# A change to a kernel

A Trainium2 kernel in raw Bass. Each change is traced through the code before it is run; then its result is given, and at the end why.

## The inputs

From the reference program:

~~~python
kernel_name = 'mk_gnn_ffn_d1_gnn_r8_7a94a8'
_drawn_inputs = setup_inputs
def setup_inputs(seed: int=0):
    np.random.seed(seed)
    _w = jnp.asarray
    def _rec_inputs():
        import jax
        import jax.numpy as jnp
        _gk = jax.random.key(seed)
        x = -0.0003713 + 1 * jax.random.normal(jax.random.fold_in(_gk, 1), (6250, 256), jnp.float32)
        src = jax.random.randint(jax.random.fold_in(_gk, 2), (100000,), 0, 6250, jnp.int32)
        dst = jnp.minimum((6250 * jax.random.uniform(jax.random.fold_in(_gk, 3), (100000,)) ** 2.0).astype(jnp.int32), 49999)
        _o = jnp.argsort(dst, stable=True)
        src = src[_o]
        dst = dst[_o]
        return (x, src, dst)
    x, src, dst = _rec_inputs()
    def _L0_gnn_setup():
        import jax, jax.numpy as jnp
        import numpy as np
        N, E, D_IN, D_OUT = (6250, 200000, 256, 256)
        key = jax.random.key(seed)
        k1, k2, k3, k4, k5, k6 = jax.random.split(key, 6)
        x = jax.random.normal(k1, (N, D_IN), dtype=jnp.float32)
        edge_index = jax.random.randint(k2, (2, E), 0, N, dtype=jnp.int64)
        s = 1.0 / np.sqrt(D_IN)
        W1 = jax.random.uniform(k3, (D_OUT, D_IN), minval=-s, maxval=s, dtype=jnp.float32)
        b1 = jax.random.uniform(k4, (D_OUT,), minval=-s, maxval=s, dtype=jnp.float32)
        W2 = jax.random.uniform(k5, (D_OUT, D_IN), minval=-s, maxval=s, dtype=jnp.float32)
        b2 = jax.random.uniform(k6, (D_OUT,), minval=-s, maxval=s, dtype=jnp.float32)
        return {'x': x, 'W1': W1, 'b1': b1, 'W2': W2, 'b2': b2, 'edge_index': edge_index}
    _L0_gnn_all = _L0_gnn_setup()
    _L0_gnn_in = {k: v for k, v in _L0_gnn_all.items() if k in ('W1', 'b1', 'W2', 'b2')}
    del _L0_gnn_all
    def _L0_ffn_setup():
        import jax, jax.numpy as jnp
        import numpy as np
        B, S, D, H, E, K = (8, 1024, 256, 1024, 8, 2)
        key = jax.random.key(seed)
        ks = jax.random.split(key, 7)
        s_in = 1.0 / np.sqrt(D)
        s_hid = 1.0 / np.sqrt(H)
        return {'x': jax.random.normal(ks[0], (B, S, D), dtype=jnp.float32), 'Wg': jax.random.uniform(ks[1], (E, D), jnp.float32, -s_in, s_in), 'bg': jax.random.uniform(ks[2], (E,), jnp.float32, -s_in, s_in), 'W1': jax.random.uniform(ks[3], (E, H, D), jnp.float32, -s_in, s_in), 'b1': jax.random.uniform(ks[4], (E, H), jnp.float32, -s_in, s_in), 'W2': jax.random.uniform(ks[5], (E, D, H), jnp.float32, -s_hid, s_hid), 'b2': jax.random.uniform(ks[6], (E, D), jnp.float32, -s_hid, s_hid)}
    _L0_ffn_all = _L0_ffn_setup()
    _L0_ffn_in = {k: v for k, v in _L0_ffn_all.items() if k in ('Wg', 'bg', 'W1', 'b1', 'W2', 'b2')}
    del _L0_ffn_all
    return {'x': x, 'src': src, 'dst': dst, 'L0_gnn_W1': _L0_gnn_in['W1'], 'L0_gnn_b1': _L0_gnn_in['b1'], 'L0_gnn_W2': _L0_gnn_in['W2'], 'L0_gnn_b2': _L0_gnn_in['b2'], 'L0_ffn_Wg': _L0_ffn_in['Wg'], 'L0_ffn_bg': _L0_ffn_in['bg'], 'L0_ffn_W1': _L0_ffn_in['W1'], 'L0_ffn_b1': _L0_ffn_in['b1'], 'L0_ffn_W2': _L0_ffn_in['W2'], 'L0_ffn_b2': _L0_ffn_in['b2']}
def setup_inputs(seed=0):
    import zlib
    import numpy as np
    out = dict(_drawn_inputs(seed))
    spreads = {}
    factors = {'L0_ffn_b1': 6.405, 'L0_ffn_b2': 5.036}
    for name, (base, spread) in spreads.items():
        noise = np.random.default_rng([zlib.crc32(name.encode()), seed]).standard_normal(out[name].shape)
        drawn = base * np.exp(spread * noise) if base else spread * noise
        out[name] = jnp.asarray(drawn.astype(out[name].dtype))
    for name, factor in factors.items():
        out[name] = (out[name] * factor).astype(out[name].dtype)
    return out
~~~

## The kernel

This version passes the check below. Parts that the changes do not touch are left out, as marked.

~~~python
from contextlib import ExitStack
import concourse.bass as bass
from concourse import mybir
ALU = mybir.AluOpType
ACT = mybir.ActivationFunctionType
AX = mybir.AxisListType
F32 = mybir.dt.float32
F16 = mybir.dt.float16
I32 = mybir.dt.int32
ENG = mybir.EngineType
P = 128
N = 6250
D = 256
# ... lines 14 to 19 left out
NT = -(-N // P)
# ... lines 21 to 27 left out
EC = EDGES // EP
COLS = [128, 176, 240, 256]
NG = len(COLS)
COL0 = [sum(COLS[:g]) for g in range(NG + 1)]
HALVES = 2
UNIT = HALVES * P
UNITS = [-(-EP * c // UNIT) for c in COLS]
UNIT0 = [sum(UNITS[:g]) for g in range(NG + 1)]
CH = [HALVES * u for u in UNITS]
SEGS = [-(-(u + NT - 1) // 8) * 8 for u in UNITS]
SEG0 = [sum(SEGS[:g]) for g in range(NG + 1)]
RUN = SEGS[0:NG - 1] + [UNITS[NG - 1] + NT - 1]
ALL = SEG0[NG - 1] + RUN[NG - 1]
CHMAX, UMAX, SMAX = max(CH), max(UNITS), max(SEGS)
COUNTS = 1023
assert SEG0[NG] <= COUNTS
RU = 8
BACK = 4
WIDE = 16
BW = NT + 1
TH = WIDE // 2 * BW
RT = [c // WIDE for c in COLS]
RT0 = [sum(RT[:g]) for g in range(NG + 1)]
OH0 = [2 * a for a in RT0]
PC = 8
BY_ACT = 4
FIRST_PLACED = (33, 50)
PT = [c // PC for c in COLS]
PT0 = [sum(PT[:g]) for g in range(NG + 1)]
OHB = 3
QUAD = 4
SEG_BANKS = (0, 1, 2, 3, 6, 7)
NPS = len(SEG_BANKS)
YB = 12
AHEAD = 10
BY_DVE = 4
LAG = 2
FAR = 4
PB = 3
def parts_of(span):
    a, b = 8 * span // 100, 42 * span // 100
    return (0, a), a + LAG + 1, (a + LAG + 2, b), b + LAG + 1, (b + LAG + 2, span - FAR + LAG)
COUNT, START, RANK, WHERE, PLACE = zip(*(parts_of(n - 16) for n in SEGS[0:NG - 1]))
TABLE = [(r[1] + 6, r[1] + 10, r[1] + 14, n - 15, n - 11, n - 7) for r, n in zip(RANK, SEGS)]
SELF = (4, 118)
PAIRS = -(-NT // 2)
STEPS = 2 * PAIRS + 4
def blocks_of(p):
    return range(2 * p, min(2 * p + 2, NT))
def added_in(t):
    return 2 * (t // 2) + 5
FIRST = UNITS[NG - 1] - 3
DRAIN = FIRST + NT + 18
TINY = 1e-30
assert SELF[1] + 4 <= FIRST
UE = U * E
# ... lines 84 to 103 stand in the diff
    return (n + buckets * (size - 1)) // size
TILES = most_blocks(K * N, E, T)
SLOTS = (TILES + TILES % 2) * T
SC = SLOTS // P
PAIRED = TILES // 2
COLS_E = K * NT
TX = -(-COLS_E // TC)
FB = CHUNK[1]
COLS_A = K * FB
TA = COLS_A // TC
SB = SC - NA
assert NA * T + E * (T - 1) <= COLS_A * P and COLS_A % TC == 0 and NA % 2 == 0 and TT == 1
def scaled_before(g, c):
    return PT0[g] * PC + c - (PC - BY_ACT) * PT[0] if g else c // PC * BY_ACT + c % PC
class Count:
    def __init__(self):
        self.k = 0
    def value(self):
        return self.k
    def up(self):
        self.k += 1
        return self.k
def share(window, total, k):
    a, b = window
    if not a <= k < b:
        return range(0)
    return range(total * (k - a) // (b - a), total * (k - a + 1) // (b - a))
def gnn_moe(nc, x, xt, src, dst, gw1t, gw2t, gb1, gb2, wgt, bg, w1, b1, w2, b2, out):
    ytab = nc.dram_tensor("ytab", [NP, D], F32, kind="Internal").ap()
    xtab = nc.dram_tensor("xtab", [NP + 1, D], F32, kind="Internal").ap()
    ptab = nc.dram_tensor("ptab", [K * NP, 1], F32, kind="Internal").ap()
    xtab_a = nc.dram_tensor("xtab_a", [FB * P + 1, D], F32, kind="Internal").ap()
    ptab_a = nc.dram_tensor("ptab_a", [COLS_A * P, 1], F32, kind="Internal").ap()
    with ExitStack() as ctx:
        def sb(name, shape, dt=F32):
            return ctx.enter_context(nc.sbuf_tensor(name, shape, dt))
        def sem(name):
            return ctx.enter_context(nc.semaphore(name))
        bank = [ctx.enter_context(nc.psum_tensor(f"bank{i}", [P, 512], F32)) for i in range(8)]
        rank_a, rank_b = bank[4:6]
        placed, misc = rank_a, rank_b
        ident = sb("ident", [P, P])
        ones = sb("ones", [P, P])
        before = sb("before", [P, P])
        iota = sb("iota", [P, P + 1])
        iota_c = sb("iota_c", [P, 512], F16)
        zeros = sb("zeros", [P, P], F16)
        ones16 = sb("ones16", [P, P], F16)
        tri16 = sb("tri16", [P, P], F16)
        rem16 = sb("rem16", [P, P], F16)
        lanes16 = sb("lanes16", [P, P], F16)
        down = sb("down", [P, E])
        part = sb("part", [P, 3])
        node = sb("node", [P, NT, D])
        agg = sb("agg", [P, NT * W])
        agg3 = agg[:, :].rearrange("p (t w) -> p t w", w=W)
        xT = agg[:, 0:NT * D].rearrange("p (i k n) -> p i k n", i=NB, k=DK)
        xn = sb("xn", [P, U, D])
        total, less_mean, square = (sb(n, [P, NT]) for n in ("total", "less_mean", "square"))
# ... lines 163 to 171 left out
        arena = sb("arena", [P, ROOM])
# ... lines 173 to 209 left out
        onehot16 = [take16(QUAD * HALVES * P).rearrange("p (k m) -> p k m", m=P) for _ in range(2)]
        onehot = [take(QUAD * HALVES * P).rearrange("p (k h m) -> p k h m", h=HALVES, m=P) for _ in range(2)]
# ... lines 212 to 289 left out
        G = range(NG)
# ... lines 291 to 293 left out
        s_sumx, s_lm, s_lma, s_sqx, s_std, s_rstd = (sem(n) for n in ("summed", "less_mean", "less_mean_by_act", "squared", "std", "rstd"))
# ... lines 295 to 306 left out
        s_ge, s_e1, s_unit, s_e3, s_low, s_rowtab, s_lane, s_e6, s_laneT, s_e8, s_tab = (sem(n) for n in (
# ... lines 308 to 314 left out
        s_h, s_nm2, s_sq2, s_std2, s_xn2, s_tr2, s_xT2 = (sem(n) for n in ("h_ready", "less_mean2", "squared2", "std2", "normed2", "transposed2", "xT2_ready"))
# ... lines 316 to 352 left out
        def _(sp):
# ... lines 354 to 374 left out
            store_y(3)
            sp.dma_start(gb[:, 0], gb1.rearrange("(a n) -> a n", a=1).to_broadcast([P, D])).then_inc(s_w, 16)
            sp.dma_start(gb[:, 1], gb2.rearrange("(a n) -> a n", a=1).to_broadcast([P, D])).then_inc(s_w, 16)
            store_y(4)
            sp.dma_start(gate_w[:, :, :], wgt.rearrange("p (k e) -> p k e", e=E)).then_inc(s_w, 16)
            sp.dma_start(gate_b[:, :], bg.rearrange("(a n) -> a n", a=1).to_broadcast([P, E])).then_inc(s_w, 16)
            store_y(5)
            sp.dma_start(xtab[0:1, :], x[0:1, :]).then_inc(s_w, 16)
            sp.dma_start(xtab_a[0:1, :], x[0:1, :]).then_inc(s_w, 16)
            for j in range(6, -(-NT // 4)):
                store_y(j)
            def free(v):
                g = max(g for g in G if UNIT0[g] <= v)
                k = v - UNIT0[g]
                if k % 16 == 0:
                    sp.wait_ge(s_tab, g + 1)
                    sp.sem_inc(s_pass)
                    done[:] = [n_segs & COUNTS for n_segs in loaded(ENG.SP, until[g % 2], k, min(16, UNITS[g] - k), 2 * SEG0[NG])]
                sp.wait_ge(s_agg, done[k % 16] if k < UNITS[g] - 1 else SEG0[g] + RUN[g])
                sp.sem_inc(s_free)
            done = []
            for v in range(UNIT0[NG]):
                sp.wait_ge(s_row[v % RU], 16 * HALVES * (v // RU + 1))
                sp.sem_inc(s_units)
                if v >= BACK:
                    free(v - BACK)
            def stored_late(blocks):
                for t in blocks:
                    sp.wait_ge(s_xn2, t + 1)
                    sp.dma_start(xt_v[t], xn[:, t % U, :]).then_inc(s_xst[t % U], 16)
            sp.wait_ge(s_h, FREED)
            sp.wait_ge(s_texp, 1)
            def weights(j, b, first):
                e = sp.value_load(texp[0:1, bass.ds(j, 1)], min_val=0, max_val=E - 1)
                new = 1
                if not first:
                    new = e != sp.value_load(texp[0:1, bass.ds(j - 2, 1)], min_val=0, max_val=E - 1)
                    sp.wait_ge(s_fh, (j - 1) * HB)
                    sp.wait_ge(s_fr, (j - 1) * HB)
                    sp.sem_inc(s_pass)
                sp.dma_start(w1b[:, b].rearrange("p k h -> p (k h)"),
                             w1[bass.ds(e, 1)].rearrange("e p n -> (e p) n"), cond=new).then_inc(s_w1[b], 16)
                sp.dma_start(b1b[:, b], b1[bass.ds(e, 1)].rearrange("e p n -> (e p) n"), cond=new).then_inc(s_w1[b], 16)
                if not first:
                    sp.wait_ge(s_fo, j - 1)
                    sp.sem_inc(s_pass)
                sp.dma_start(w2b[:, b].rearrange("p k d -> p (k d)"),
                             w2[bass.ds(e, 1)].rearrange("e p n -> (e p) n"), cond=new).then_inc(s_w2[b], 16)
                sp.dma_start(b2b[:, b], b2[bass.ds(e, 1), :].to_broadcast([P, D]), cond=new).then_inc(s_w2[b], 16)
            for j in range(NA):
                weights(j, j % 2, j < 2)
                if j == 1:
                    stored_late(LATE_BESIDE[0])
                if j == 2:
                    stored_late(LATE_BESIDE[1])
                if j == 3:
# ... lines 431 to 440 stand in the diff
            sp.wait_ge(s_texp, 2)
            sp.sem_inc(s_pass)
            with sp.Fori(NA // 2, PAIRED) as i:
                for b in range(2):
                    weights(i * 2 + b, b, False)
            for j in range(2 * PAIRED, TILES):
                weights(j, j % 2, False)
            for b in range(2):
                sp.wait_ge(s_sc2[b], 16 * TT * ((TILES + 1 - b) // 2))
        @block.gpsimd
        def _(pool):
            def count_up(tile, pattern, start=0, down_lanes=0):
                pool.iota(tile, pattern=pattern, base=start, channel_multiplier=down_lanes,
                          allow_small_or_imprecise_dtypes=True).then_inc(s_const, 1)
            pool.memset(node[:, NT - 1, :], 0.0).then_inc(s_tail0, 1)
            pool.memset(xT[:, NB - 1, :, N - (NB - 1) * U * P:U * P], 0.0).then_inc(s_tail0, 1)
            pool.memset(ones[:, :], 1.0).then_inc(s_const, 1)
            pool.memset(ones16[:, :], 1.0).then_inc(s_const, 1)
            pool.memset(eps[:, :], EPS).then_inc(s_const, 1)
            pool.memset(zeros[:, :], 0.0).then_inc(s_const, 1)
            pool.memset(s0[:, 0:2], 0.0).then_inc(s_const, 1)
            pool.memset(prod0[:, 0:2], 0.0).then_inc(s_const, 1)
            count_up(iota[:, :], [[1, P + 1]])
            count_up(iota_c[:, :], [[1, 512]])
            count_up(lanes16[:, :], [[1, P]], 1)
            count_up(part[:, 0:1], [[1, 1]], 0, 1)
            count_up(part[:, 1:2], [[1, 1]], P, 1)
            count_up(part[:, 2:3], [[1, 1]], 1, 1)
            pool.wait_ge(s_const, 12)
            def triangle(tile, of, op, a, down_lanes):
                pool.affine_select(out=tile, in_=of, compare_op=op, fill=0.0, base=0,
                                   pattern=[[a, P]], channel_multiplier=down_lanes).then_inc(s_const, 1)
            triangle(ident[:, :], ones[:, :], ALU.is_equal, -1, 1)
            triangle(tri16[:, :], ones16[:, :], ALU.is_gt, 1, -1)
            triangle(rem16[:, :], ones16[:, :], ALU.is_ge, -1, 1)
            triangle(before[:, :], ones[:, :], ALU.is_gt, 1, -1)
            count_up(down[:, :], [[-1, E]], E)
            def means(i):
                at = slice(i * U, (i + 1) * U)
                pool.wait_ge(s_sumx, i + 1)
                pool.tensor_scalar(less_mean[:, at], total[:, at], -1.0 / D, None, ALU.mult).then_inc(s_lm, 1)
            def cleared(i):
                at = slice(i * U, (i + 1) * U)
                pool.wait_ge(s_mm, min((i + 1) * U + 1, NT))
                pool.memset(agg3[:, at, 0:D], 0.0).then_inc(s_clear, 1)
                pool.memset(agg3[:, at, D:W], TINY).then_inc(s_clear, 1)
            for i in range(BY_DVE):
                means(i)
            for i in range(NB):
                cleared(i)
            for b in range(3):
                pool.wait_ge(s_yst[b], 16 * (5 if b == 0 else 4))
            pool.memset(rows[:, :, :, D:W], 1.0).then_inc(s_ones, 1)
            for g in G:
                pool.wait_ge(s_rowtab, g + 1)
                for k in range(UNITS[g]):
# ... lines 497 to 505 left out
            pool.wait_ge(s_h, FREED_X)
# ... lines 507 to 561 left out
                    fetch(j + 3, 1 - j % 2, True)
                deliver(j, j % 2, (j + 1) // 2)
                if j + 2 < TILES:
                    fetch_weights(j + 2, j % 2)
        @block.scalar
        def _(act):
            act.wait_ge(s_const, 5)
            def mean(t):
                if t % U == 0:
                    act.wait_ge(s_x[t // U], 16 if t // U < NB - 1 else 32)
                act.activation(junk[U + t % U], row_of(t), ACT.Copy, scale=-1.0 / D, accum_out=less_mean[:, t:t + 1]).then_inc(s_lma, 1)
            def squares(t):
                if t >= BY_DVE * U:
                    act.wait_ge(s_lma, t + 1 - BY_DVE * U)
                elif t % U == 0:
                    act.wait_ge(s_lm, t // U + 1)
                act.activation(junk[t % U], row_of(t), ACT.Square, bias=less_mean[:, t:t + 1], accum_out=square[:, t:t + 1]).then_inc(s_sqx, 1)
            def roots(i):
                act.wait_ge(s_sqx, (i + 1) * U)
                at = slice(i * U, (i + 1) * U)
                act.activation(std[:, at], square[:, at], ACT.Sqrt, bias=eps[:, 0:1], scale=1.0 / D).then_inc(s_std, 1)
            def keep_y(t):
                act.wait_ge(s_mm, t + 1)
                if t >= YB:
                    act.wait_ge(s_yst[t // 4 % 3], 16 * (t // YB))
                if t % U == 0:
                    act.wait_ge(s_rstd, t // U + 1)
                act.activation(ybuf[:, t % YB, :], bank[t % 4][:, 0:D], ACT.Copy, scale=rstd[:, t:t + 1]).then_inc(s_y, 1)
            def spread(t):
                if BY_DVE * U <= t + 2 < NT:
                    mean(t + 2)
                squares(t)
                if t % U == U - 1:
                    roots(t // U)
            def scaled_column(g, c):
                j, u = PT0[g] + c // PC, c % PC
                if u == 0:
                    act.wait_ge(s_q, j + 1)
                    if j >= PB:
                        act.wait_ge(s_pt, j - PB + 1)
                    act.sem_inc(s_pass)
                at = slice(COL0[g] + c, COL0[g] + c + 1)
                act.activation(val[j % PB][0:EP, u, 0, :], ohq[j % PB][0:EP, u, :], ACT.Copy, scale=val1[0:EP, at]).then_inc(s_va, 1)
            for t in range(AHEAD):
                spread(t)
            for t in range(NT + 1):
                if t + AHEAD < NT:
                    spread(t + AHEAD)
                if t < NT:
                    keep_y(t)
                for c in share(FIRST_PLACED, COLS[0], t + 1):
                    if c % PC < BY_ACT:
                        scaled_column(0, c)
            def lanes_widened(q):
                act.wait_ge(s_oh16, q + 1)
                if q >= 2:
# ... lines 618 to 628 stand in the diff
                    act.wait_ge(s_sq2, t - 1)
                act.activation(junk2[:, t % 2], row_of(t), ACT.Square, bias=less_mean[:, t:t + 1], accum_out=square[:, t:t + 1]).then_inc(s_sq2, 1)
            def roots_h(i):
                act.wait_ge(s_sq2, (i + 1) * U)
                at = slice(i * U, (i + 1) * U)
                act.activation(std[:, at], square[:, at], ACT.Sqrt, bias=eps[:, 0:1], scale=1.0 / D).then_inc(s_std2, 1)
            def turn_h(t):
                act.wait_ge(s_tr2, t + 1)
                if t >= XT:
                    act.wait_ge(s_gate, t - XT + 1)
                act.activation(turned[:, t % XT, :], bank[4 + t % 2][:, 0:D], ACT.Copy).then_inc(s_xT2, 1)
            def normed(t):
                i, u = t // U, t % U
                act.wait_ge(s_rs2, i + 1)
                if i > 0:
                    act.wait_ge(s_xst[u], 16 * i)
                    act.wait_ge(s_xa[u], 16 * min(i, FB // U))
                act.activation(xn[:, u, :], row_of(t), ACT.Identity, bias=less_mean_scaled[:, t:t + 1], scale=rstd[:, t:t + 1]).then_inc(s_xn2, 1)
            def stored(t):
                act.wait_ge(s_xn2, t + 1)
                if t < FB:
                    act.dma_start(xa_v[t], xn[:, t % U, :]).then_inc(s_xa[t % U], 16)
                act.dma_start(xt_v[t], xn[:, t % U, :]).then_inc(s_xst[t % U], 16)
            def kept(i):
                a = i * U * P
                full = U if i < NB - 1 else U - 1
                act.wait_ge(s_h, (i + 1) * U)
                act.dma_start(out[a:a + full * P, :].rearrange("(u p) d -> p u d", p=P), node[:, i * U:i * U + full, :]).then_inc(s_out, 16)
                if i == NB - 1:
                    act.dma_start(out[(NT - 1) * P:N, :], node[0:TAIL, NT - 1, :]).then_inc(s_out, 16)
            def tail(r):
# ... lines 660 to 665 stand in the diff
                    if (r - 6) % U == U - 1:
                        roots_h((r - 6) // U)
                if 0 <= r - 16 < LATE:
                    normed(r - 16)
                if 0 <= r - 17 < LATE:
                    stored(r - 17)
                if r == RANKED + 1:
                    act.wait_ge(s_dif, 1)
                    act.activation(ex[:, 0:FB], top[:, 1, 0:FB], ACT.Exp).then_inc(s_exp, 1)
                if r == RANKED + 6:
                    act.wait_ge(s_pT, 1)
                    act.activation(prob_rows[0:COLS_A, :], bank[3][0:COLS_A, 0:P], ACT.Copy).then_inc(s_prow, 1)
                if r == RANKED + 7:
                    act.wait_ge(s_prow, 1)
                    act.dma_start(ptab_a.rearrange("(c p) a -> c (p a)", p=P), prob_rows[0:COLS_A, :]).then_inc(s_ptab, 16)
                if 0 <= r - RANKED - 11 < TA:
                    token_rows(r - RANKED - 11)
                if r == RANKED + 17:
                    act.wait_ge(s_gidx, 1)
                    gstaging(0, 0, False)
                    gstaging(1, 1, False)
                if r == RANKED + 18:
                    act.wait_ge(s_route, 1)
                    pstaging(0, 0, None)
                    pstaging(1, 1, None)
            def token_rows(j):
                act.wait_ge(s_qx, j + 1)
                if j >= RX:
                    act.wait_ge(s_px, j - RX + 1)
                act.activation(ohqv[j % RX][:, 0:TC], ohqx[j % RX][:, 0:TC], ACT.Copy, scale=part[:, 2:3]).then_inc(s_qv, 1)
            def gstaging(j, b, wait):
                if wait:
                    act.wait_ge(s_ft, j - 1)
                act.activation(gstage[:, b], gidx[:, bass.ds(j * TT, TT)], ACT.Copy).then_inc(s_gst, 1)
            def pstaging(j, b, half):
                if half is not None:
                    act.wait_ge(s_pg[b], 16 * TT * half)
                act.activation(pstage[:, b], pidx[:, bass.ds(j * TT, TT)], ACT.Copy).then_inc(s_pst, 1)
            lanes_widened(0)
            for g in G:
                for k in range(RUN[g]):
                    q = (SEG0[g] + k) // QUAD + 1
                    if k % QUAD == 0 and q < DIRECT:
                        lanes_widened(q)
                    if g < 3:
                        for c in share(PLACE[g], COLS[g + 1], k):
                            scaled_column(g + 1, c)
                    else:
                        for t in share(SELF, STEPS, k - LAG):
                            if t % 2 == 1 and t // 2 < PAIRS:
                                turned_in(t // 2)
                        tail(k - FIRST)
            def relu(j, b, half):
                act.wait_ge(s_w1[b], (half + 1) * 32)
                for m in range(HB):
                    act.wait_ge(s_fh, j * HB + m + 1)
# ... lines 722 to 724 left out
            def sstaging(j, b, half):
                if half is not None:
                    act.wait_ge(s_sc2[b], half * 16 * TT)
                act.activation(sstage[:, b], oidx[:, bass.ds(j * TT, TT)], ACT.Copy).then_inc(s_sst, 1)
# ... lines 729 to 731 left out
            for j in range(NA):
# ... lines 733 to 737 left out
                if j == 4:
                    act.wait_ge(s_pT, 2)
                    act.wait_ge(s_ptab, 16)
                    act.activation(prob_rows[0:COLS_E, :], bank[4][0:COLS_E, 0:P], ACT.Copy).then_inc(s_prow, 1)
# ... lines 742 to 755 left out
                for t in LATE_BESIDE.get(j, range(0)):
# ... lines 757 to 773 left out
        def _(pe):
# ... lines 775 to 806 left out
            def place(g, c):
                j, u = PT0[g] + c // PC, c % PC
                if c == 0:
                    if g > 0:
                        pe.wait_ge(s_tab, g)
# ... lines 812 to 824 left out
            def segment_blocks(s):
                pe.wait_ge(s_ge, s + 1)
                if s > 0:
                    pe.wait_ge(s_tab, s)
# ... lines 829 to 898 left out
            def turned_h(t):
                pe.wait_ge(s_h, t + 1)
# ... lines 901 to 981 left out
            for g in G:
                for k in range(RUN[g]):
                    n = SEG0[g] + k
                    if k == 0:
                        pe.wait_ge(s_tab, g + 1)
                        pe.sem_inc(s_pass)
                    if k % 16 == 0:
                        m = min(16, SEGS[g] - k)
                        at = loaded(ENG.PE, slot[g % 2], k, m, (RU - 1) * HALVES * W)
                        upto = [n_units & COUNTS for n_units in loaded(ENG.PE, need[g % 2], k // 2, m // 2, UNIT0[NG])]
# ... lines 992 to 994 left out
                    if k % QUAD == 0:
                        q = n // QUAD
                        if q < DIRECT:
                            pe.wait_ge(s_oh, q + 1)
                        else:
                            pe.wait_ge(s_ohd, q - DIRECT + 1)
# ... lines 1001 to 1003 left out
                    for h in range(HALVES):
                        mm = pe.matmul(bank[bank_of(n)][:, 0:W], onehot[n // QUAD % 2][:, n % QUAD, h, :], pair[:, h * W:(h + 1) * W],
# ... lines 1006 to 1086 left out
        def _(v):
# ... lines 1088 to 1182 left out
            def segment_units(s):
# ... lines 1184 to 1188 left out
                begun(v.scalar_tensor_tensor(out=until[b][0:1, 0:UNITS[s]], in0=misc[0:1, SMAX:SMAX + UNITS[s]], scalar=float(SEG0[s]),
# ... lines 1190 to 1221 left out
            def lanes_of(s):
# ... lines 1223 to 1235 left out
                v.sem_inc(s_tab)
            def sums(i):
                v.wait_ge(s_x[i], 16 if i < NB - 1 else 32)
                at = slice(i * U, (i + 1) * U)
                v.tensor_reduce(total[:, at], node[:, at, :], AX.X, ALU.add).then_inc(s_sumx, 1)
# ... lines 1241 to 1282 left out
            for i in range(PT[0]):
                place_tile(0, i)
                if i == 1:
                    segment_units(0)
                if i == 6:
                    reciprocals(6)
                if i == 5:
                    segment_bounds(0)
            rows_listed(0)
            lanes_kept(0)
            lanes_of(0)
            v.wait_ge(s_w, 16 * 7)
            begun(v.tensor_tensor(gb[:, 0], gb[:, 0], gb[:, 1], ALU.add))
            def lane_onehots(q):
                g = max(g for g in G if SEG0[g] <= q * QUAD)
                k = q * QUAD - SEG0[g]
                m = QUAD * HALVES
                if q < DIRECT:
                    if q >= 2:
                        v.wait_ge(s_oh, q - 1)
                    made, ready = onehot16[q % 2], s_oh16
                else:
                    v.wait_ge(s_agg, QUAD * (q - 1))
                    made, ready = onehot[q % 2].rearrange("p k h m -> p (k h) m"), s_ohd
                v.tensor_tensor(made.rearrange("p k (m r) -> p k m r", r=2),
                                lanes16[:, :].rearrange("p (a m r) -> p a m r", a=1, r=2).to_broadcast([P, m, P // 2, 2]),
                                lane2[g % 2][:, k:k + QUAD].rearrange("p k h (a r) -> p (k h) a r", a=1).to_broadcast([P, m, P // 2, 2]),
                                ALU.is_equal).then_inc(ready, 1)
            def centred_weights():
                v.wait_ge(s_w1s, 1)
                v.scalar_tensor_tensor(out=gw[:, 0], in0=bank[5][:, 0:D].rearrange("p (a n) -> p a n", a=1).to_broadcast([P, DK, D]),
                                       scalar=-1.0 / D, in1=gw[:, 0], op0=ALU.mult, op1=ALU.add).then_inc(s_w1c, 1)
                v.scalar_tensor_tensor(out=gate_w[:, :, :], in0=bank[5][:, D:D + E].rearrange("p (a n) -> p a n", a=1).to_broadcast([P, DK, E]),
                                       scalar=-1.0 / D, in1=gate_w[:, :, :], op0=ALU.mult, op1=ALU.add).then_inc(s_w1c, 1)
            def self_steps(t):
                if t % 2 == 1 and t >= 5:
                    p = (t - 5) // 2
                    v.wait_ge(s_mm1, p + 1)
                    for u, m in enumerate(blocks_of(p)):
                        v.scalar_tensor_tensor(out=row_of(m), in0=bank[4 + p % 2][:, u * D:(u + 1) * D], scalar=rstd[:, m:m + 1], in1=row_of(m),
                                               op0=ALU.mult, op1=ALU.add).then_inc(s_add1, 1)
            def biased(i):
                v.wait_ge(s_add1, (i + 1) * U)
                a = node[:, i * U:(i + 1) * U, :]
                v.tensor_tensor(a, a, gb[:, 0:1, :].to_broadcast([P, U, D]), ALU.add).then_inc(s_bias, 1)
            def routing_constants():
                for a, b in zip(CHUNK, CHUNK[1:]):
                    begun(v.tensor_scalar(fresh_of[:, a * E:b * E].rearrange("p (e n) -> p e n", e=E),
                                          iota[:, 0:b - a].rearrange("p (a n) -> p a n", a=1).to_broadcast([P, E, b - a]), 1.0, None, ALU.min))
                begun(v.tensor_scalar(col2, iota[:, 0:COLS_E].rearrange("p (c r) -> p c r", r=1).to_broadcast([P, COLS_E, 2]), float(P), None, ALU.mult))
                begun(v.tensor_scalar(below[:, 0, :], iota[:, 0:E], 0.0, None, ALU.mult))
                begun(v.tensor_scalar(late, part[:, 0:1], float(TAIL), None, ALU.is_lt))
            def inverse(t):
                if t == 0:
                    v.wait_ge(s_bias, NB)
                v.wait_ge(s_sum, SEG0[NG - 1] + UNITS[NG - 1] + t)
                begun(v.reciprocal(rcnt[:, t:t + 1], agg3[:, t, D:W]))
# ... lines 1340 to 1348 stand in the diff
                step(v.reciprocal(rstd[:, at], std[:, at]))
                v.tensor_tensor(less_mean_scaled[:, at], less_mean[:, at], rstd[:, at], ALU.mult).then_inc(s_rs2, 1)
            def each_expert(a, n):
                return a.rearrange("p (n a) -> p n a", a=1).to_broadcast([P, n, E])
            def each_node(a, n):
                return a.rearrange("p (a e) -> p a e", a=1).to_broadcast([P, n, E])
            def scores(i):
                at = slice(i * U, (i + 1) * U)
                v.wait_ge(s_gate, (i + 1) * U)
                ins = v.tensor_tensor(score[:, at], bank[6 + i % 2][:, 0:UE].rearrange("p (u e) -> p u e", e=E), each_expert(rstd[:, at], U), ALU.mult)
                ins.then_inc(s_gadd, 1)
                v.wait_ge(s_gadd, i + 1)
                step(v.tensor_tensor(score[:, at], score[:, at], each_node(gate_b[:, :], U), ALU.add))
            def chunk(c):
                return slice(CHUNK[c], CHUNK[c + 1]), CHUNK[c + 1] - CHUNK[c]
            def by_expert(a, c):
                return a[:, CHUNK[c] * E:CHUNK[c + 1] * E].rearrange("p (e n) -> p e n", e=E)
            def highest(c, k):
                at, n = chunk(c)
                step(v.tensor_reduce(top[:, k, at], score[:, at], AX.X, ALU.max))
            def ties(c, k):
                at, n = chunk(c)
                step(v.tensor_tensor(prodx[:, at], score[:, at], each_expert(top[:, k, at], n), ALU.is_equal))
                step(v.tensor_tensor(prodx[:, at], prodx[:, at], each_node(down[:, :], n), ALU.mult))
            def first_of_ties(c, k):
                at, n = chunk(c)
                step(v.tensor_reduce(chosen[:, at], prodx[:, at], AX.X, ALU.max))
                step(v.tensor_tensor(sel[k][:, at], each_node(down[:, :], n), each_expert(chosen[:, at], n), ALU.is_equal))
            def others(c):
                at, n = chunk(c)
                step(v.scalar_tensor_tensor(out=score[:, at], in0=sel[0][:, at], scalar=-3e38, in1=score[:, at], op0=ALU.mult, op1=ALU.add))
            def counted_tokens(c):
                at, n = chunk(c)
                if c == NCH - 1:
                    for k in range(K):
                        begun(v.tensor_scalar(sel[k][:, NT - 1], sel[k][:, NT - 1], late, None, ALU.mult))
                    settle()
                step(v.tensor_tensor(by_expert(both_of, c), sel[0][:, at].rearrange("p n e -> p e n"), sel[1][:, at].rearrange("p n e -> p e n"), ALU.add))
                step(v.tensor_reduce(tot[:, c, :], by_expert(both_of, c), AX.X, ALU.add))
                step(v.tensor_tensor(below[:, c + 1, :], below[:, c, :], tot[:, c, :], ALU.add))
                v.sem_inc(s_tot)
            def scanned(c):
                at = slice(CHUNK[c] * E, CHUNK[c + 1] * E)
                begun(v.tensor_tensor_scan(incl_of[:, at], fresh_of[:, at], both_of[:, at], 0.0, ALU.mult, ALU.add))
            def choices(c, n):
                if n in (0, 4):
                    highest(c, n // 4)
                if n in (1, 5):
                    ties(c, n // 4)
                if n in (2, 6):
                    first_of_ties(c, n // 4)
                if n == 3:
                    others(c)
                if n == 7:
                    counted_tokens(c)
                if n == 8:
                    scanned(c)
# ... lines 1406 to 1428 left out
                step(v.tensor_scalar(gotx[1][:, 0:b - a], found, 0.0, float(NOWHERE), ALU.is_equal, ALU.mult))
                step(v.scalar_tensor_tensor(out=gidx[:, a:b], in0=found, scalar=1.0, in1=gotx[0][:, 0:b - a], op0=ALU.max, op1=ALU.add))
                v.sem_inc(s_gidx)
                begun(v.tensor_scalar(pidx[:, a:b], found, 1.0, -1.0, ALU.max, ALU.add))
                step(v.scalar_tensor_tensor(out=oidx[:, a:b], in0=gidx[:, a:b], scalar=-1.0, in1=gotx[1][:, 0:b - a], op0=ALU.add, op1=ALU.add))
                v.sem_inc(s_route)
            def first_tiles(n):
                at = slice(0, FB)
                if n == 0:
                    v.tensor_tensor(top[:, 1, at], top[:, 1, at], top[:, 0, at], ALU.subtract).then_inc(s_dif, 1)
                if n == 2:
                    v.wait_ge(s_exp, 1)
                    step(v.tensor_scalar(prob_a[:, 1], ex[:, at], 1.0, None, ALU.add))
                    step(v.reciprocal(prob_a[:, 0], prob_a[:, 1]))
                    v.tensor_tensor(prob_a[:, 1], ex[:, at], prob_a[:, 0], ALU.mult).then_inc(s_prob, 1)
                    v.wait_ge(s_sums, 1)
                    begun(v.tensor_copy(tiles_i[0], bank[3][:, 0:E]))
                    step(v.tensor_copy(base_a, bank[3][:, E:2 * E]))
                    v.sem_inc(s_kept)
                if n == 3:
                    step(v.tensor_scalar(tiles_i[1], tiles_i[0], 7, None, ALU.logical_shift_right))
                    step(v.tensor_copy(tiles_f, tiles_i[1]))
                    step(v.tensor_tensor_scan(tiles_to, tiles_f, zeros[:, 0:E], 0.0, ALU.add, ALU.add))
                    step(v.tensor_tensor(tiles_to, tiles_to, tiles_f, ALU.subtract))
                if n == 4:
                    begun(v.tensor_scalar(slot_of, tiles_to, float(T), None, ALU.mult))
                    step(v.tensor_scalar(consumed, tiles_to, -1.0, float(NA), ALU.mult, ALU.add))
                    step(v.scalar_tensor_tensor(out=consumed, in0=consumed, scalar=0.0, in1=tiles_f, op0=ALU.max, op1=ALU.min))
                    begun(v.tensor_tensor(base_a, base_a, slot_of, ALU.add))
                    step(v.tensor_scalar(consumed, consumed, float(T), None, ALU.mult))
                if n == 5:
                    begun(v.tensor_tensor(limit, consumed, slot_of, ALU.add))
                    step(v.tensor_tensor(score[:, at], by_expert(incl_of, 0).rearrange("p e n -> p n e"), each_node(base_a, FB), ALU.add))
                    step(v.tensor_tensor(taken, score[:, at], each_node(limit, FB), ALU.is_gt))
                if n == 6:
                    step(v.scalar_tensor_tensor(out=score[:, at], in0=taken, scalar=float(4 * SLOTS), in1=score[:, at], op0=ALU.mult, op1=ALU.add))
                    begun(v.tensor_scalar(taken, taken, -float(4 * SLOTS), float(4 * SLOTS), ALU.mult, ALU.add))
                    begun(v.tensor_copy(prob[:, :, at], prob_a))
                if n in (7, 8):
                    step(v.tensor_tensor(prodx[:, at], sel[n - 7][:, at], score[:, at], ALU.mult))
                    step(v.tensor_reduce(tokpos[:, n - 7, at], prodx[:, at], AX.X, ALU.add))
                if n == 9:
                    step(v.tensor_scalar(tok_ai[0].rearrange("p (k t) -> p k t", k=K), tokpos[:, :, at], -1.0, None, ALU.add))
                    begun(v.tensor_scalar(tok_ai[1], tok_ai[0], 7, None, ALU.logical_shift_right))
                    step(v.tensor_scalar(tok_ai[2], tok_ai[0], P - 1, None, ALU.bitwise_and))
                    begun(v.tensor_copy(tok_c2[:, 0:COLS_A], two_of(tok_ai[1], COLS_A)))
                    step(v.tensor_copy(tok_q2[:, 0:COLS_A], two_of(tok_ai[2], COLS_A)))
                if 0 <= n - 10 < TA:
                    token_tile(n - 10)
                if n == 14:
                    tile_experts(0, NA, ge_a, ge_an)
                if n == 16:
                    v.wait_ge(s_pl, 1)
                    v.wait_ge(s_texp, 1)
                    listed(bank[3][:, 0:NA], 0, NA, FB * P)
            def tail(r):
# ... lines 1485 to 1492 stand in the diff
                        do(i)
                for c in range(NCH):
                    choices(c, r - 9 - CHUNK[c + 1])
                if 0 <= r - 3 < NT:
                    settle()
                    h_row(r - 3)
                first_tiles(r - RANKED)
            def tile_of(window, s, k):
                return [c // PC for c in share(window, COLS[s], k) if c % PC == 0]
            def beside(g, k):
                if g < 3:
                    s = g + 1
                    for t in share(COUNT[g], RT[s], k):
                        block_onehots(s, t, False)
                    if k == START[g]:
                        starts(s)
                    for t in share(RANK[g], RT[s] + 1, k):
                        rank_slot(s, t)
                    if k == WHERE[g]:
                        positions(s)
                    for i in tile_of(PLACE[g], s, k):
                        place_tile(s, i)
                    for at, do in zip(TABLE[g], (segment_steps, segment_units, segment_bounds, rows_listed, lanes_kept, lanes_of)):
                        if k == at:
                            do(s)
                else:
                    if k == LAG + 1:
                        centred_weights()
                    if k == LAG + 2:
                        routing_constants()
                    for t in share(SELF, STEPS, k):
                        self_steps(t)
                    for i in range(NB):
                        if k == SELF[0] + (SELF[1] - SELF[0]) * (added_in(i * U + U - 1) + 1) // STEPS + 1:
                            biased(i)
                    tail(k - FIRST)
            v.wait_ge(s_clear, 2 * NB)
            lane_onehots(0)
            for g in G:
                for k in range(RUN[g]):
                    n = SEG0[g] + k
                    if k % 16 == 0:
                        at = loaded(ENG.DVE, offs[g % 2], k, min(16, SEGS[g] - k), (NT - 1) * W)
                    if k % QUAD == 0 and n // QUAD + 1 < SEG0[NG] // QUAD:
                        lane_onehots(n // QUAD + 1)
                    v.wait_ge(s_agg, n + 1)
                    if n > 0:
                        v.wait_ge(s_sum, n)
                    a = agg[:, bass.ds(at[k % 16], W)]
                    v.tensor_tensor(a, a, bank[bank_of(n)][:, 0:W], ALU.add).then_inc(s_sum, 1)
                    beside(g, k)
            def totals_read():
                v.wait_ge(s_sums, 2)
                step(v.tensor_tensor(tiles_f, bank[4][:, 0:E], consumed, ALU.subtract))
                step(v.tensor_scalar(tiles_i[0], tiles_f, float(T - 1), None, ALU.add))
                step(v.tensor_scalar(tiles_i[1], tiles_i[0], 7, None, ALU.logical_shift_right))
# ... lines 1549 to 1657 left out
~~~

## The check

Each version is built for the chip and then run in the instruction-level simulator with its race detector on. The run must end, and the outputs must be finite and agree with the reference within bounds. A version can fail by a data race, a semaphore race, a deadlock, NaN or inf, wrong values, a read of memory that it has not written, or a refusal by the build. The simulator fills memory that was never written with NaN and refuses most reads of bytes that still belong to an earlier tile. The race detector takes semaphore waits and drains, with what follows from them, as order. Queue order serves between TensorE's matmuls and transposes, except in the row-tile case below; on another engine it does not order a compute instruction's write after an earlier compute instruction's read, whatever the distance. It also counts as data races, when nothing orders them, two engines on one PSUM bank and 32-partition quadrant, reads included; two matmuls from different row tiles of one tiling mode into one bank and quadrant; and two Pool instructions in which different Q7 cores both read or both write the same 16 partitions, the cores being counted from each operand's start partition. A wait on an engine's compute instruction covers its earlier compute instructions. Most reads of SBUF or PSUM bytes last written under another tensor's name are refused, padding included.

## Change 1, to the kernel above

~~~diff
--- before.py
+++ after.py
@@ -84,20 +84,20 @@
 SPREAD = 512 // UE
 CHUNK = [0, 14, 35, 42, 49]
 NCH = len(CHUNK) - 1
-LATE = 28
+LATE = 35
 TC = 7
 RX = 3
 NA = 10
 RING3 = SEG0[NG - 1] + FIRST
 RANKED = 32
-LATE_BESIDE = {0: range(28, 33), 1: range(33, 38), 2: range(38, 43), 3: range(43, 45), 4: range(45, 47), 5: range(47, 49)}
+LATE_BESIDE = {0: range(35, 37), 1: range(37, 42), 2: range(42, 47), 3: range(47, 49)}
 TAKEN = (3, 8)
 def bank_of(n):
     return SEG_BANKS[n % NPS] if n < RING3 else (n - RING3) % 3
 def free_after(n):
     return n - NPS + 1 if n < RING3 else max(RING3, n - 3 + 1)
 NOWHERE = 1 << 20
-DIRECT = SEG0[3] // QUAD
+DIRECT = SEG0[2] // QUAD
 T = 128
 TT = T // P
 def most_blocks(n, buckets, size):
@@ -431,10 +431,6 @@
                     stored_late(LATE_BESIDE[2])
                 if j == 4:
                     stored_late(LATE_BESIDE[3])
-                if j == 5:
-                    stored_late(LATE_BESIDE[4])
-                if j == 6:
-                    stored_late(LATE_BESIDE[5])
                 if j == 6:
                     sp.wait_ge(s_prow, 2)
                     sp.dma_start(ptab.rearrange("(c p) a -> c (p a)", p=P), prob_rows[0:COLS_E, :]).then_inc(s_ptab, 16)
@@ -618,11 +614,16 @@
                     act.wait_ge(s_agg, QUAD * (q - 1))
                 act.activation(onehot[q % 2].rearrange("p k h m -> p (k h) m"), onehot16[q % 2], ACT.Copy).then_inc(s_oh, 1)
             def turned_in(p):
+                if p == 0:
+                    act.wait_ge(s_tab, NG)
                 if p >= 2:
                     act.wait_ge(s_mm1, p - 1)
                 first = 2 * p * P
                 n = min(2 * P, N - first)
                 act.dma_start(turned2[:, p % 2, :, 0:n], xt_cols[:, :, first:first + n]).then_inc(s_xT1[p % 2], 16)
+            def moment(t):
+                act.wait_ge(s_h, t + 1)
+                act.activation(less_mean[:, t:t + 1], total[:, t:t + 1], ACT.Copy, scale=-1.0 / D).then_inc(s_nm2, 1)
             def spread_h(t):
                 act.wait_ge(s_nm2, t + 1)
                 if t >= 2:
@@ -660,6 +661,8 @@
                 i, u = divmod(r - 12, U)
                 if u == 0 and 0 <= i < NB:
                     kept(i)
+                if 0 <= r - 5 < NT:
+                    moment(r - 5)
                 if 0 <= r - 6 < NT:
                     turn_h(r - 6)
                     spread_h(r - 6)
@@ -1340,9 +1343,6 @@
             def h_row(t):
                 v.scalar_tensor_tensor(out=row_of(t), in0=agg3[:, t, 0:D], scalar=rcnt[:, t:t + 1], in1=row_of(t),
                                        op0=ALU.mult, op1=ALU.add, accum_out=total[:, t:t + 1]).then_inc(s_h, 1)
-            def moment(t):
-                v.wait_ge(s_h, t + 1)
-                v.tensor_scalar(less_mean[:, t:t + 1], total[:, t:t + 1], -1.0 / D, None, ALU.mult).then_inc(s_nm2, 1)
             def spread_out(i):
                 at = slice(i * U, (i + 1) * U)
                 v.wait_ge(s_std2, i + 1)
@@ -1485,8 +1485,6 @@
                 settle()
                 if 0 <= r - 3 < NT:
                     inverse(r - 3)
-                if 0 <= r - 4 < NT:
-                    moment(r - 4)
                 for at, do in enumerate((spread_out, scores)):
                     i, u = divmod(r - 14 - at, U)
                     if u == 0 and 0 <= i < NB:
~~~

### Trace

1. Hunks in order.
 - `LATE` 28→35 and `LATE_BESIDE` shrinks to four ranges: `xn`, `s_xn2`, `s_xst`, `s_xa`, `xt_v`.
 - `DIRECT` becomes `SEG0[2] // QUAD`: `onehot16`, `onehot`, `s_oh16`, `s_oh`, `s_ohd`.
 - SP loses the late stores at j==5 and the first one at j==6.
 - `turned_in(0)` gains a wait on `s_tab` for NG, before the DMA into `turned2`.
 - `moment` moves from DVE to ACT: `total`, `less_mean`, `s_h`, `s_nm2`.
 - ACT `tail` calls `moment(r-5)`; DVE `tail` drops `moment(r-4)`.

2. Numbers. COLS sum to 800, so 100000 edges give EP 125. UNITS are 63, 86, 118, 125. With NT=49, SEGS are 112, 136, 168, 176 and SEG0 is 0, 112, 248, 416, 592. RUN[3] is 173 and FIRST is 122, so the printed loop reaches r=50. `DIRECT` falls from 104 to 62.

3. Does `LATE_BESIDE` cover every tile once? ACT's tail takes t 0..34; the four ranges are 35-36, 37-41, 42-46 and 47-48, ending at NT-1=48. Nothing is missing or doubled. SP issues range 0 at j==1, range 1 at j==2, range 2 at j==3 and range 3 at j==4. The removed calls would index keys that no longer exist.

4. Is `stored(34)` reached? `normed(34)` falls at r=50 and `stored(34)` at r=51, one past the printed loop. ACT also needs `turn_h(48)` and `roots_h(6)` at r=54, in the version that passes. The rounds after 50 therefore run in left-out lines. `DRAIN - FIRST` is 67.

5. `normed` in the tail: t=28 at r=44 waits `s_rs2` 5, which DVE's `spread_out(4)` makes at r=42. That waits `s_std2` 5 from `roots_h(4)`, ACT r=40. t=34 at r=50 needs the same value. The reuse of `xn[:, u]` for t=28 (u=0, i=4) waits `s_xst[0]` 64, the stores of t 0, 7, 14, 21, with 21 issued at r=38. `s_xa[0]` needs 32, from t 0 and 7. No circle appears.

6. Slot reuse across the handover from ACT to SP. `normed(35)` waits `s_xst[0]` 80, with t=28 as the fifth store, by ACT. SP stores 35 only after `s_xn2` 36, so its increments cannot fill the earlier wait. For u=6, `normed(41)` waits 80, the fifth store being t=34. For t=42, 96 needs 35, which SP stored after `weights(1)`. At j=2, t 44-46 need stores 37-39; at j=3, 47-48 need 40-41. Both sets are in range 1.

7. Could SP and ACT block each other there? SP's `weights(0)` and `weights(1)` wait on no tile result, then it stores 35-36 after ACT's j=0. `weights(2)` needs `s_fh` and `s_fr` of tile 0 and `s_fo` 1; then 37-41 need ACT's j=1. ACT's j=2 needs `weights(2)` and stores 37-39, all behind only earlier tiles. SP issues `weights(3)` before it waits for `s_xn2` 47 from ACT's j=2. `weights(4)` needs tiles 0..2, not ACT's tile 4. Each edge points backwards. The body around `for t in LATE_BESIDE.get(j...)` is left out.

8. `lane_onehots` around the new boundary. q=61 still goes through `onehot16[1]`, ACT widens it, and PE waits `s_oh` 62. q=62 is made by DVE at n=244: g is 2 and k is 0, so it reads `lane2[0]`. `lanes_of(2)` fills that at k=129 of group 1, n=241, before n=244. DVE waits `s_agg` 244: PE has finished segments 0..243, thus also its reads of `onehot[0]` for q=60. PE had waited `s_oh` for q=60, so ACT's write is ordered too. PE at n=248 waits `s_ohd` 1, the first increment. A middle one, q=104, waits `s_agg` 412, and PE waits `s_ohd` 43. The last, q=147, waits 584, and PE waits 86. The fp16 equality into the fp32 `onehot` is the form group 3 already used, now through the same rearranged view.

9. Which order did ACT lose by skipping `lanes_widened` in group 2? It used to learn `s_oh16` 104 (DVE at group 2, k=160) and `s_agg` 408. Now it could arrive at `turned_in(0)` after only the placement columns. The new wait on `s_tab` 4 is met by `lanes_of(3)`, at k=SEGS[2]-7=161, later than 160. DVE by then has waited `s_agg` for every earlier segment, so PE's progress follows as well. The placement of group 3, with its val and one-hot reads, precedes those tables. The `v.sem_inc(s_tab)` is a sequencer increment; the lines that settle before it are left out, but PE and SP take their tables by the same value. `turned_in(1)` follows on the same queue after that wait.

10. Could the wait on `s_tab` 4 deadlock? DVE needs `scaled_column(3, c)`, which ACT issues during g=2, before any g=3 step. `scaled_column` has its own `s_q` and `s_pt` waits, and its slot reuse does not rely on `s_agg`. The wait can be met.

11. `moment` on ACT. Does it read `total` too early? It waits `s_h` t+1, and `h_row(t)` with its `accum_out` carries that increment. t=0: DVE r=3, ACT r=5. t=48: DVE r=51, ACT r=53. DVE at those rounds needs no later ACT work: segment one-hots come from DVE, and `spread_out(i)` at r=14+7i needs ACT's r=12+7i. `moment` precedes `turn_h` and `spread_h` in a round, and `spread_h(t)` waits `s_nm2` t+1, which the previous round produced. SBUF fp32 to SBUF fp32 with an immediate scale is legal on ScalarE.

12. Write after read on `less_mean`: queue order would not serve on ACT. The layer-1 readers are `squares`, and `roots(6)` waited `s_sqx` 49, covering all of them. Pool's writes of the first 28 columns were met through `s_lm`; ACT's own through `s_lma`.

13. DVE reads `less_mean` in `spread_out(i)`. It waits `s_std2` i+1; `roots_h(i)` waited `s_sq2`, whose producers waited `s_nm2`. All seven columns are complete, and later moments write other columns.

14. The removed `v.wait_ge(s_h, t + 1)` also told DVE that its own `h_row` had ended. In round r, `inverse` begins a reciprocal after `h_row(r-4)`, and `settle()` waits for it before `h_row(r-3)`, so it covers the same row. After r=51 the steps of `spread_out` and the choices wait on later DVE instructions. `total` is not rewritten in the printed code.

15. Weighing. No printed line leaves an access open. The riskiest is the `turned2` DMA now that ACT runs free of the segment loop; `act.wait_ge(s_tab, NG)` closes it. Second is `less_mean` between ACT and DVE, closed by `s_nm2` and `s_std2`. The remaining doubt lies in left-out arena aliases and the left-out ACT rounds after r=50. The forecast is a pass.

Verdict before the run: it passes the check (chance of passing: 82 in 100).

### Result

The version passed the check. It also gave the right result on a Trainium2 chip.

## Why change 1 passed

A near version failed with a data race:

~~~text
RaceCondition: Single-core race (core 0)
WRITE(arena) without proper synchronization with prior op READ(arena) which is Activation instruction #903, but this WRITE is only synchronized with Activation instructions through #902. The current op is SDMA packets on HWDGE queue of Activation (qActDynamicHW) engines 0,1,2,3,4,5,6,7,8,9,10,11,12,13,14,15 (#1 on engine 0).
Prior Instruction I-8657 : ACT Activation out=[dt.float16@arena_set+25032:[[46200, 125], [1, 128]]] in=[dt.float16@arena_set+21704:[[46200, 125], [1, 128]], 0, dt.float32@arena_set+4890:[[23100, 125], [1, 1]], 0] func=ActivationFunctionType.Copy  update:S[scaled_by_scalar]++1
[cut]
~~~

From that version to this one:

~~~diff
--- before.py
+++ after.py
@@ -615,4 +615,6 @@
                 act.activation(onehot[q % 2].rearrange("p k h m -> p (k h) m"), onehot16[q % 2], ACT.Copy).then_inc(s_oh, 1)
             def turned_in(p):
+                if p == 0:
+                    act.wait_ge(s_tab, NG)
                 if p >= 2:
                     act.wait_ge(s_mm1, p - 1)
~~~

The easiest break was `turned_in`, whose DMAs land in bytes of `arena` that the `scaled_column` copies read. It sits on ACT's queue behind the `scaled_column` copies. The Trainium skill's PSUM page says a sequencer waits only for earlier instructions to be dispatched, so queue order does not show that such a copy has finished reading.

Before the change, `lanes_widened` ran until q=103 and waited `s_oh16` 104, made by DVE at k=160 of group 2. That likely gave ACT the order by the way. With `DIRECT` at 62 no such wait remains in group 2, and without the added lines nothing in `turned_in(0)` itself waits.

The near version shows it. The message names an ACT Copy reading fp16 with a per-partition scale, `scaled_by_scalar` incremented, which fits `scaled_column`, and a write by the ACT DMA queue synchronised only through #902 while the read is #903. The two versions differ only by `if p == 0:` and `act.wait_ge(s_tab, NG)`. That wait needs `lanes_of(3)`, whose tables follow the placement of group 3, which consumes the scaled columns. The links inside `place` and DVE's table steps are left out.

The rule, a completion wait before the DMA overwrites those bytes, comes from the message and that page.

The trace in hindsight. The forecast was right. Step 9 decided it: it saw that ACT lost the waits in `lanes_widened` and that `s_tab` 4 replaces them. The recounted values hold: SEG0 0, 112, 248, 416, 592; `DIRECT` 104 to 62; k=160 and 161; `s_ohd` 1, 43, 86. Step 9 rested on left-out lines for what precedes `v.sem_inc(s_tab)`, and steps 4 and 7 on left-out ACT rounds and body. The pass settles those doubts in the simulator, and the chip run gave the right result. The trace did not name the read that the near version's message names, only its kind.

To carry over. When a change removes an engine's periodic waits, check each DMA later issued on that queue into reused SBUF: the engine's own earlier reads need a completion wait, direct or through consumers, or an explicit drain.
